# A change to a kernel

A Trainium2 kernel in Tile for eight cores. Each change is traced through the code before it is run; then its result is given, and at the end why.

## The inputs

From the reference program:

~~~python
kernel_name = 'mk_xattn_ffn_d1_seqx_r8_16c7c4'
~~~

The reference program's inputs, by name, type and shape, before any split over the cores:

~~~text
x: bfloat16 [4, 256, 256]
ctx_1024: bfloat16 [4, 256, 128]
L0_xattn_in_proj_w: bfloat16 [256, 128]
L0_xattn_conv_w: bfloat16 [256, 1, 4]
L0_xattn_conv_b: bfloat16 [256]
L0_xattn_x_proj_w: bfloat16 [40, 256]
L0_xattn_dt_proj_w: bfloat16 [256, 8]
L0_xattn_dt_proj_b: bfloat16 [256]
L0_xattn_A_log: bfloat16 [256, 16]
L0_xattn_D: bfloat16 [256]
L0_ffn_gate_w: bfloat16 [256, 16]
L0_ffn_expert_bias: bfloat16 [16]
L0_ffn_shared_gate_w: bfloat16 [256, 128]
L0_ffn_shared_up_w: bfloat16 [256, 128]
L0_ffn_shared_down_w: bfloat16 [128, 256]
L0_ffn_experts_gate_up: bfloat16 [16, 256, 256]
L0_ffn_experts_down: bfloat16 [16, 128, 256]
~~~

## The kernel

This version passes the check below.

~~~python
from concourse import bass, mybir
from concourse.libnrt import get_dma_mask_from_physical, PhysicalAddress, logical_to_physical_core_id
BF = mybir.dt.bfloat16
F32 = mybir.dt.float32
AF = mybir.ActivationFunctionType
OP = mybir.AluOpType
EN = mybir.EngineType
def input_shard_spec():
    b = ("core_a", "core_b")
    return {
        "x": (b, "hbm", None),
        "ctx_1024": (b, None, None),
        "L0_xattn_dt_proj_w": ("hbm", None),
        "L0_xattn_dt_proj_b": ("hbm",),
        "L0_xattn_A_log": ("hbm", None),
        "L0_xattn_D": ("hbm",),
    }
def _phys(rank_on_chip, arm):
    first = arm.logical - arm.logical % 8
    return logical_to_physical_core_id(first + rank_on_chip, arm.node_id_4 & 1, trn_type="TRN2")
def kernel(tc, ins, outs):
    nc = tc.nc
    out = outs[0]
    V, S, T, G = nc.vector, nc.scalar, nc.tensor, nc.gpsimd
    w = {k[3:]: v for k, v in ins.items() if k.startswith("L0_")}
    order = {EN.PE, EN.Activation, EN.DVE, EN.Pool, EN.SP}
    with (
        tc.sbuf_pool(name="sb", bufs=1) as P,
        tc.sbuf_pool(name="rot", bufs=3) as R,
        tc.psum_pool(name="psb", bufs=6) as PB,
        tc.psum_pool(name="psa", bufs=1) as PA,
        tc.manual_schedule(engines=order),
    ):
        def bank(shape, dtype=F32):
            return PB.tile(shape, dtype, name="bank", tag="b")
        idt = P.tile([128, 128], BF, name="idt")
        G.memset(idt[:], 1.0)
        G.affine_select(out=idt[:], in_=idt[:], compare_op=OP.is_equal, fill=0.0, base=0,
                        pattern=[[-1, 128]], channel_multiplier=1)
        X = P.tile([128, 2, 128], BF, name="X")
        GA = P.tile([128, 3, 256], BF, name="GA")
        GB = P.tile([128, 4, 256], BF, name="GB")
        junk = P.tile([128, 512], BF, name="junk")
        V.memset(junk[:], 0.0)
        V.memset(GA[:].bitcast(mybir.dt.uint32), 0)
        V.memset(GB[:].bitcast(mybir.dt.uint32), 0)
        xin = P.tile([128, 2, 260], BF, name="xin")
        V.memset(xin[:, :, 0:3], 0.0)
        dA = P.tile([128, 3, 2, 256], F32, name="dA")
        V.memset(dA[:, :, :, 0:1], 0.0)
        def dummy(n, width=512):
            t = bank([128, 512])
            for _ in range(n):
                T.matmul(t[:, 0:width], lhsT=junk[:, 0:128], rhs=junk[:, 0:width], start=True, stop=True)
        cw = P.tile([128, 2, 4], BF, name="cw")
        inp = P.tile([128, 2, 128], BF, name="inp")
        ctx = P.tile([128, 2, 128], BF, name="ctx")
        xp = P.tile([40, 256], BF, name="xp")
        x = P.tile([128, 256], BF, name="x")
        dtw = P.tile([128, 8], BF, name="dtw")
        cb = P.tile([128, 2], BF, name="cb")
        dtb = P.tile([128, 1], BF, name="dtb")
        alog = P.tile([16, 128], BF, name="alog")
        dsk = P.tile([128, 1], BF, name="dsk")
        gw = P.tile([128, 2, 16], BF, name="gw")
        eb = P.tile([128, 16], BF, name="eb")
        wgu = P.tile([128, 17, 2, 256], BF, name="wgu")
        wdn = P.tile([128, 17, 256], BF, name="wdn")
        nc.sync.dma_start(ctx[:], ins["ctx_1024"].rearrange("o (c p) m -> p (o c) m", p=128))
        S.dma_start(inp[:], w["xattn_in_proj_w"].rearrange("(c p) m -> p c m", p=128))
        S.preload_act_table_set("silu_and_others")
        nc.sync.dma_start(cw[:], w["xattn_conv_w"].rearrange("(c p) o k -> p c (o k)", p=128))
        nc.sync.dma_start(xp[:], w["xattn_x_proj_w"][:, :])
        nc.sync.dma_start(dtw[:], w["xattn_dt_proj_w"][:, :])
        nc.sync.dma_start(cb[:], w["xattn_conv_b"].rearrange("(c p) -> p c", p=128), allow_slow_non_contiguous=True)
        nc.sync.dma_start(x[:], ins["x"].rearrange("o p d -> p (o d)"))
        nc.sync.dma_start(dtb[:], w["xattn_dt_proj_b"].rearrange("(p o) -> p o", o=1))
        nc.sync.dma_start(alog[:], w["xattn_A_log"].rearrange("(g e) n -> g (e n)", e=8))
        nc.sync.dma_start(dsk[:], w["xattn_D"].rearrange("(p o) -> p o", o=1))
        nc.sync.dma_start(gw[:], w["ffn_gate_w"].rearrange("(c p) e -> p c e", p=128))
        nc.sync.dma_start(eb[:], w["ffn_expert_bias"][:].partition_broadcast(128))
        nc.sync.dma_start(wgu[:, 16, :, 0:128], w["ffn_shared_gate_w"].rearrange("(c p) j -> p c j", p=128))
        nc.sync.dma_start(wgu[:, 16, :, 128:256], w["ffn_shared_up_w"].rearrange("(c p) j -> p c j", p=128))
        for e in range(0, 16, 4):
            nc.sync.dma_start(wgu[:, e:e + 4], w["ffn_experts_gate_up"][e:e + 4].rearrange("e (c p) j -> p e c j", p=128))
        nc.sync.dma_start(wdn[:, 16], w["ffn_shared_down_w"][:, :])
        for e in range(0, 16, 8):
            nc.sync.dma_start(wdn[:, e:e + 8], w["ffn_experts_down"][e:e + 8].rearrange("e p d -> p e d"))
        with tc.collective(replica_groups=[list(range(8))], shared_outs=[X[:], GA[:], GB[:]], sems=3) as cc:
            s_x, s_a, s_b = cc.sems
            mh = P.tile([128, 1], F32, name="mh")
            G.memset(mh[:], -0.5)
            pid = V.partition_id()
            h = pid % 2
            dg = P.tile([128, 2, 4, 128], BF, name="dg")
            G.tensor_tensor(dg[:, 1], idt[:].unsqueeze(1).to_broadcast([128, 4, 128]),
                            cw[:, 1].unsqueeze(2).to_broadcast([128, 4, 128]), OP.mult)
            rep = P.tile([128, 16 * 8, 16], BF, name="rep")
            G.tensor_copy(rep[:], idt[:].unsqueeze(2).to_broadcast([128, 128, 16]))
            repf = rep[:].rearrange("p (g e) n -> p g (e n)", g=16)
            red = P.tile([128, 248], BF, name="red")
            G.memset(red[:], 1.0)
            G.affine_select(out=red[:], in_=red[:], compare_op=OP.is_ge, fill=0.0, base=16 * 120,
                            pattern=[[-16, 248]], channel_multiplier=1)
            G.affine_select(out=red[:], in_=red[:], compare_op=OP.is_ge, fill=0.0, base=-16 * 120 + 15,
                            pattern=[[16, 248]], channel_multiplier=-1)
            dD = P.tile([128, 128], BF, name="dD")
            G.tensor_tensor(dD[:], idt[:], dsk[:].to_broadcast([128, 128]), OP.mult)
            dummy(4)
            dummy(1, 128)
            psc = bank([128, 256], BF)
            for j in range(2):
                T.transpose(psc[:, j * 128:(j + 1) * 128], ctx[:, j], idt[:])
            dummy(1, 256)
            psi = bank([128, 256], BF)
            for j in range(2):
                T.transpose(psi[:, j * 128:(j + 1) * 128], inp[:, j], idt[:])
            cT = P.tile([128, 256], BF, name="cT")
            V.tensor_copy(cT[:], psc[:])
            iT = P.tile([128, 256], BF, name="iT")
            S.copy(iT[:], psi[:])
            cwf = P.tile([128, 4], F32, name="cwf")
            V.tensor_copy(cwf[:], cw[:, 0])
            for k in range(2):
                V.tensor_scalar(dg[:, 0, k], idt[:], cwf[:, k:k + 1], None, OP.mult)
            dummy(1)
            dummy(1, 128)
            pxi = []
            for c in range(2):
                pxi.append(bank([128, 256]))
                T.matmul(pxi[c][:], lhsT=iT[:, c * 128:(c + 1) * 128], rhs=cT[:], start=True, stop=True)
            S.copy(xin[:, 0, 3:259], pxi[0][:])
            for k in range(2, 4):
                V.tensor_scalar(dg[:, 0, k], idt[:], cwf[:, k:k + 1], None, OP.mult)
            V.tensor_copy(xin[:, 1, 3:259], pxi[1][:])
            pst = bank([128, 2, 48], BF)
            psd = bank([8, 128], BF)
            T.transpose(psd[:], dtw[:], idt[:])
            for j in range(2):
                T.transpose(pst[:, j, 0:40], xp[:, j * 128:(j + 1) * 128], idt[0:40, 0:40])
            psv = []
            for c in range(2):
                psv.append(bank([128, 256]))
                for k in range(4):
                    T.matmul(psv[c][:], lhsT=dg[:, c, k], rhs=xin[:, c, k:k + 256], start=(k == 0), stop=(k == 3))
                if c == 0:
                    dtT = P.tile([8, 128], BF, name="dtT")
                    V.tensor_copy(dtT[:], psd[:])
                    pxd = bank([128, 2, 128])
                    for j in range(2):
                        T.matmul(pxd[:, j], lhsT=xp[0:8, j * 128:(j + 1) * 128], rhs=dtT[:], start=True, stop=True)
            xBC = P.tile([128, 2, 2, 8, 16], BF, name="xBC")
            for c in range(2):
                V.tensor_copy(xBC[:, c, 0], pst[:, c, 8:24].unsqueeze(1).to_broadcast([128, 8, 16]))
            xdt = P.tile([128, 2, 128], BF, name="xdt")
            V.tensor_copy(xdt[:], pxd[:])
            for c in range(2):
                V.tensor_copy(xBC[:, c, 1], pst[:, c, 24:40].unsqueeze(1).to_broadcast([128, 8, 16]))
            st = P.tile([128, 6], F32, name="st")
            V.bn_stats(st[:], x[:])
            mv = P.tile([128, 2], F32, name="mv")
            V.bn_aggr(mv[:], st[:])
            zr = P.tile([128, 5], F32, name="zr")
            G.tensor_scalar(zr[:, 0:1], mv[:, 1:2], 1e-5, None, OP.add)
            G.tensor_tensor(zr[:, 1:2], zr[:, 0:1], mh[:], OP.pow)
            G.tensor_tensor(zr[:, 2:3], zr[:, 1:2], mv[:, 0:1], OP.mult)
            G.tensor_scalar(zr[:, 3:5], zr[:, 1:3], -1.0, None, OP.mult)
            u = P.tile([128, 2, 256], BF, name="u")
            for c in range(2):
                S.activation(u[:, c], psv[c][:], AF.Silu, bias=cb[:, c:c + 1])
            S.preload_act_table_set("natural_log_exp_and_others")
            psx = bank([128, 2, 128], BF)
            for c in range(2):
                T.transpose(psx[:, c], x[:, c * 128:(c + 1) * 128], idt[:])
            xT = P.tile([128, 2, 128], BF, name="xT")
            V.tensor_copy(xT[:], psx[:])
            psl = bank([128, 16], BF)
            T.transpose(psl[:], alog[:], idt[0:16, 0:16])
            psdt = bank([128, 256])
            for c in range(2):
                T.matmul(psdt[:], lhsT=xdt[:, c], rhs=u[:, c], start=(c == 0), stop=(c == 1))
            psBC = [bank([128, 256]) for _ in range(2)]
            for i in range(2):
                for c in range(2):
                    T.matmul(psBC[i][:], lhsT=xBC[:, c, i].rearrange("p e n -> p (e n)"), rhs=u[:, c],
                             start=(c == 0), stop=(c == 1))
            al = P.tile([128, 16], F32, name="al")
            V.tensor_copy(al[:], psl[:])
            uo = u[:, bass.ds(h, 1)].rearrange("p o l -> p (o l)")
            uown = P.tile([128, 256], BF, name="uown")
            V.tensor_copy(uown[:], uo)
            mn = P.tile([128, 256], F32, name="mn")
            V.tensor_scalar(mn[:], psdt[:], dtb[:], 40.0, OP.add, OP.min)
            vb = P.tile([128, 256], BF, name="vb")
            V.tensor_scalar(vb[:], psdt[:], dtb[:], None, OP.add)
            BC = P.tile([128, 2, 256], BF, name="BC")
            V.tensor_copy(BC[:, 0], psBC[0][:])
            V.tensor_copy(BC[:, 1], psBC[1][:])
            S.activation(mn[:], mn[:], AF.Exp)
            ea = P.tile([128, 16], F32, name="ea")
            S.activation(ea[:], al[:], AF.Exp)
            lnb = P.tile([128, 256], BF, name="lnb")
            S.activation(lnb[:], mn[:], AF.Ln, bias=1.0)
            nA = P.tile([128, 16], F32, name="nA")
            V.tensor_scalar(nA[:], ea[:], -1.0, None, OP.mult)
            dd = P.tile([128, 2, 256], BF, name="dd")
            V.tensor_tensor(dd[:, 0], vb[:], lnb[:], OP.max)
            V.tensor_tensor(dd[:, 1], dd[:, 0], uown[:], OP.mult)
            Md = P.tile([128, 2, 128], BF, name="Md")
            G.memset(Md[:, 1], -1.0 / 256.0)
            G.tensor_scalar(Md[:, 0], idt[:], -1.0 / 256.0, None, OP.add)
            onb = P.tile([128, 128], BF, name="onb")
            G.memset(onb[:], 1.0)
            gwh = P.tile([128, 2, 16], BF, name="gwh")
            G.tensor_scalar(gwh[:], gw[:], -0.5, None, OP.mult)
            ebf = P.tile([128, 16], F32, name="ebf")
            G.tensor_scalar(ebf[:], eb[:], 2.0, None, OP.mult)
            py = PA.tile([128, 256], F32, name="py", tag="acc")
            prs, scs, bus, sts = {}, {}, {}, {}
            def both(i):
                return BC[:, i].unsqueeze(1).to_broadcast([128, 2, 256])
            def do_rep(q):
                prs[q] = [bank([128, 2, 256]) for _ in range(2)]
                for i in range(2):
                    for j in range(2):
                        T.matmul(prs[q][i][:, j], lhsT=repf[:, 2 * q + j], rhs=dd[:, i], start=True, stop=True)
            def do_dur(q):
                dur = R.tile([128, 2, 256], BF, name="dur")
                S.copy(dur[:], prs[q][1][:])
                bus[q] = R.tile([128, 2, 256], BF, name="bu")
                G.tensor_tensor(bus[q][:], dur[:], both(0), OP.mult)
            def do_exp(q):
                for j in range(2):
                    S.activation(dA[:, q % 3, j, 1:256], prs[q][0][:, j, 1:256], AF.Exp,
                                 scale=nA[:, 2 * q + j:2 * q + j + 1])
            def do_scan(q):
                sts[q] = R.tile([128, 2, 256], BF, name="st_")
                V.tensor_tensor_scan(sts[q][:].rearrange("p j l -> p (j l)"),
                                     dA[:, q % 3].rearrange("p j l -> p (j l)"),
                                     bus[q][:].rearrange("p j l -> p (j l)"), 0.0, OP.mult, OP.add)
            on_pool = (5,)
            def do_c(q):
                scs[q] = R.tile([128, 2, 256], BF, name="sc_")
                (G if q in on_pool else V).tensor_tensor(scs[q][:], sts[q][:], both(1), OP.mult)
            def do_red(q):
                for j in range(2):
                    g = 2 * q + j
                    T.matmul(py[:], lhsT=red[:, 120 - 8 * g:248 - 8 * g], rhs=scs[q][:, j], start=False,
                             stop=(q == 7 and j == 1))
            do_rep(0)
            do_rep(1)
            do_exp(0)
            bus[0] = R.tile([128, 2, 256], BF, name="bu")
            V.tensor_tensor(bus[0][:], prs[0][1][:], both(0), OP.mult)
            T.matmul(py[:], lhsT=dD[:], rhs=uown[:], start=True, stop=False)
            do_dur(1)
            do_exp(1)
            do_rep(2)
            do_scan(0)
            do_c(0)
            dummy(1)
            pcm = PA.tile([128, 16], F32, name="pcm", tag="res")
            for c in range(2):
                T.matmul(pcm[:], lhsT=onb[:], rhs=gwh[:, c], start=(c == 0), stop=(c == 1))
            cm = P.tile([128, 16], F32, name="cm")
            zt = P.tile([128, 256], F32, name="zt")
            ze = P.tile([128, 256], F32, name="ze")
            sz = P.tile([128, 256], F32, name="sz")
            late = None
            for q in range(1, 8):
                if q + 1 < 8:
                    do_dur(q + 1)
                    do_exp(q + 1)
                if q == 3:
                    S.copy(cm[:], pcm[:])
                if q == 4:
                    S.activation(zt[:], x[:], AF.Identity, scale=zr[:, 1:2], bias=zr[:, 4:5])
                    S.activation(ze[:], x[:], AF.Exp, scale=zr[:, 3:4], bias=zr[:, 2:3])
                if q == 5:
                    S.activation(ze[:], ze[:], AF.Ln, bias=1.0)
                if q == 6:
                    S.activation(ze[:], ze[:], AF.Exp, scale=-1.0)
                    S.preload_act_table_set("silu_and_others")
                    G.tensor_tensor(sz[:], zt[:], ze[:], OP.mult)
                if q + 2 < 8:
                    do_rep(q + 2)
                if q < 4:
                    dummy(1)
                if q > 5:
                    dummy(2)
                do_scan(q)
                if q - 1 in on_pool:
                    do_c(q - 1)
                    late = q - 1
                    continue
                if q > 1:
                    do_c(q - 1)
                do_red(q - 1)
                if late is not None:
                    do_red(late)
                    late = None
            do_c(7)
            if late is not None:
                do_red(late)
            do_red(7)
            snd = P.tile([128, 128], BF, name="snd")
            oth = bass.ds((1 - h) * 128, 128)
            own = bass.ds(h * 128, 128)
            V.tensor_tensor(snd[:], py[:, oth], sz[:, oth], OP.mult)
            V.tensor_tensor(X[:, bass.ds(h, 1)].rearrange("p o l -> p (o l)"), py[:, own], sz[:, own], OP.mult)
            for arm in tc.SwitchCoreId([EN.Pool], n=512):
                me = arm.pa
                hh = me.phys & 1
                to = PhysicalAddress.from_phys(me.phys ^ 1)
                cc.remote_dma(X[:, hh], snd[:], remote_sem=s_x, pid=to.pnc, routing_id=to.rid,
                              dma_engine_mask=get_dma_mask_from_physical(me.phys, to.phys))
            px = bank([128, 2, 128])
            for c in range(2):
                for k in range(2):
                    T.matmul(px[:, c], lhsT=Md[:, c ^ k], rhs=xT[:, k], start=(c == 0 and k == 0), stop=False)
            pl = bank([128, 16])
            for k in range(2):
                T.matmul(pl[:], lhsT=xT[:, k], rhs=gwh[:, k], start=(k == 0), stop=False)
            x1 = PA.tile([128, 256], F32, name="x1", tag="res")
            T.matmul(x1[:], lhsT=idt[:], rhs=x[:], start=True, stop=False)
            dummy(3)
            cc.wait_inc(s_x, 16, acquire=[X[:]])
            for c in range(2):
                for k in range(2):
                    T.matmul(px[:, c], lhsT=Md[:, c ^ k], rhs=X[:, k], start=False, stop=(c == 1 and k == 1))
            for c in range(2):
                T.matmul(x1[:, c * 128:(c + 1) * 128], lhsT=X[:, c], rhs=idt[:], start=False, stop=(c == 1))
            for k in range(2):
                T.matmul(pl[:], lhsT=X[:, k], rhs=gwh[:, k], start=False, stop=(k == 1))
            xb = P.tile([128, 2, 128], BF, name="xb")
            S.copy(xb[:], px[:])
            st2 = P.tile([128, 6], F32, name="st2")
            V.bn_stats(st2[:], x1[:])
            mv2 = P.tile([128, 2], F32, name="mv2")
            V.bn_aggr(mv2[:], st2[:])
            r = P.tile([128, 2], F32, name="r")
            G.tensor_scalar(r[:, 0:1], mv2[:, 1:2], 1e-5, None, OP.add)
            G.tensor_tensor(r[:, 1:2], r[:, 0:1], mh[:], OP.pow)
            rr = r[:, 1:2]
            nl = P.tile([128, 16], F32, name="nl")
            V.scalar_tensor_tensor(nl[:], cm[:], mv2[:, 0:1], pl[:], OP.mult, OP.subtract)
            sg = P.tile([128, 16], F32, name="sg")
            S.activation(sg[:], nl[:], AF.Tanh, scale=rr)
            sel = P.tile([128, 16], F32, name="sel")
            m8 = P.tile([128, 8], F32, name="m8")
            cbu = P.tile([128, 16], F32, name="cbu")
            cs = P.tile([128, 1], F32, name="cs")
            cr = P.tile([128, 16], F32, name="cr")
            dgc = P.tile([128, 17, 128], BF, name="dgc")
            po = PA.tile([128, 256], F32, name="po", tag="acc")
            xs = P.tile([128, 256], F32, name="xs")
            units = [[e, e + 1] for e in range(0, 14, 2)] + [[14, 15], [16]]
            NU = len(units)
            pgs, sls, hss, hts = {}, {}, {}, {}
            def do_gu(i):
                es = units[i]
                n = len(es)
                pgs[i] = bank([128, 2, 256])
                for c in range(2):
                    T.matmul(pgs[i][:, 0:n], lhsT=xb[:, c], rhs=wgu[:, es[0]:es[0] + n, c],
                             start=(c == 0), stop=(c == 1))
            def do_silu(i):
                n = len(units[i])
                sls[i] = R.tile([128, 2, 128], BF, name="sl", bufs=5)
                S.activation(sls[i][:, 0:n], pgs[i][:, 0:n, 0:128], AF.Silu, scale=rr)
            def do_mul(i):
                n = len(units[i])
                hss[i] = R.tile([128, 2, 128], BF, name="hs", bufs=5)
                V.tensor_tensor(hss[i][:, 0:n], pgs[i][:, 0:n, 128:256], sls[i][:, 0:n], OP.mult)
            def do_tr(i):
                n = len(units[i])
                pt = bank([128, 2, 128])
                for k, e in enumerate(units[i]):
                    T.matmul(pt[:, k], lhsT=hss[i][:, k], rhs=dgc[:, e], start=True, stop=True)
                hts[i] = R.tile([128, 2, 128], BF, name="ht")
                if i == NU - 1:
                    V.tensor_copy(hts[i][:, 0:n], pt[:, 0:n])
                else:
                    S.copy(hts[i][:, 0:n], pt[:, 0:n])
            def do_down(i):
                for k, e in enumerate(units[i]):
                    T.matmul(po[:], lhsT=hts[i][:, k], rhs=wdn[:, e], start=(e == 0), stop=(e == 16))
            ahead = 5
            for i in range(ahead):
                do_gu(i)
                do_silu(i)
            V.tensor_tensor(sel[:], sg[:], ebf[:], OP.add)
            V.tensor_scalar(sg[:], sg[:], 0.5, 0.5, OP.mult, OP.add)
            V.max(m8[:], sel[:])
            V.scalar_tensor_tensor(cbu[:], sel[:], m8[:, 1:2], sg[:], OP.is_ge, OP.mult, accum_out=cs[:])
            do_mul(0)
            for e in range(6, 16, 2):
                G.tensor_tensor(dgc[:, e:e + 2], idt[:].unsqueeze(1).to_broadcast([128, 2, 128]),
                                cbu[:, e:e + 2].unsqueeze(2).to_broadcast([128, 2, 128]), OP.mult)
            for i in range(3):
                for e in units[i]:
                    V.tensor_scalar(dgc[:, e], idt[:], cbu[:, e:e + 1], None, OP.mult)
                do_mul(i + 1)
            V.tensor_scalar(cs[:], cs[:], 1e-20, None, OP.add)
            do_mul(4)
            V.tensor_scalar(dgc[:, 16], idt[:], cs[:], None, OP.mult)
            V.reciprocal(cr[:, 0:1], cs[:])
            V.tensor_tensor(cr[:, 1:2], cr[:, 0:1], rr, OP.mult)
            for i in range(NU + 2):
                if i < NU:
                    do_tr(i)
                if i == 0:
                    S.copy(xs[:], x1[:])
                if i + ahead < NU:
                    do_gu(i + ahead)
                    do_silu(i + ahead)
                    do_mul(i + ahead)
                if i >= 2:
                    do_down(i - 2)
            ob = P.tile([128, 256], BF, name="ob")
            V.scalar_tensor_tensor(ob[:], po[:], cr[:, 1:2], xs[:], OP.mult, OP.add)
            outv = out.rearrange("b (h p) d -> p (b h) d", p=128)
            for arm in tc.SwitchCoreId([EN.Pool], n=512):
                me, r_ = arm.pa, arm.logical % 8
                zero = _phys(0, arm)
                if r_:
                    to = PhysicalAddress.from_phys(zero)
                    cc.remote_dma(GA[:, r_ - 1] if r_ < 4 else GB[:, r_ - 4], ob[:],
                                  remote_sem=s_a if r_ < 4 else s_b, pid=to.pnc, routing_id=to.rid,
                                  dma_engine_mask=get_dma_mask_from_physical(me.phys, to.phys))
                else:
                    for rk, sem, buf in ((range(1, 4), s_a, GA), (range(4, 8), s_b, GB)):
                        total = sum(bin(get_dma_mask_from_physical(_phys(k, arm), me.phys)).count("1") for k in rk)
                        cc.wait_inc(sem, total, acquire=[buf[:]])
            S.dma_start(outv[:, 0], ob[:])
            S.dma_start(outv[:, 1:4], GA[:])
            nc.sync.dma_start(outv[:, 4:8], GB[:])
~~~

## The check

Each version is built for the chip and then run in the instruction-level simulator with its race detector on. The run must end, and the outputs must be finite and agree with the reference within bounds. A version can fail by a data race, a semaphore race, a deadlock, NaN or inf, wrong values, a read of memory that it has not written, or a refusal by the build. The simulator fills memory that was never written with NaN and refuses most reads of bytes that still belong to an earlier tile. Tile gives a tile its slot at its first write; tiles of one tag take their slots in the order in which the code first writes them, while other ready work may be reordered; a deadlock over slots is found when the kernel is built.

## Change 1, to the kernel above

~~~diff
--- before.py
+++ after.py
@@ -133,29 +133,15 @@
             for k in range(2, 4):
                 V.tensor_scalar(dg[:, 0, k], idt[:], cwf[:, k:k + 1], None, OP.mult)
             V.tensor_copy(xin[:, 1, 3:259], pxi[1][:])
-            pst = bank([128, 2, 48], BF)
             psd = bank([8, 128], BF)
             T.transpose(psd[:], dtw[:], idt[:])
-            for j in range(2):
-                T.transpose(pst[:, j, 0:40], xp[:, j * 128:(j + 1) * 128], idt[0:40, 0:40])
+            dtT = P.tile([8, 128], BF, name="dtT")
+            S.copy(dtT[:], psd[:])
             psv = []
             for c in range(2):
                 psv.append(bank([128, 256]))
                 for k in range(4):
                     T.matmul(psv[c][:], lhsT=dg[:, c, k], rhs=xin[:, c, k:k + 256], start=(k == 0), stop=(k == 3))
-                if c == 0:
-                    dtT = P.tile([8, 128], BF, name="dtT")
-                    V.tensor_copy(dtT[:], psd[:])
-                    pxd = bank([128, 2, 128])
-                    for j in range(2):
-                        T.matmul(pxd[:, j], lhsT=xp[0:8, j * 128:(j + 1) * 128], rhs=dtT[:], start=True, stop=True)
-            xBC = P.tile([128, 2, 2, 8, 16], BF, name="xBC")
-            for c in range(2):
-                V.tensor_copy(xBC[:, c, 0], pst[:, c, 8:24].unsqueeze(1).to_broadcast([128, 8, 16]))
-            xdt = P.tile([128, 2, 128], BF, name="xdt")
-            V.tensor_copy(xdt[:], pxd[:])
-            for c in range(2):
-                V.tensor_copy(xBC[:, c, 1], pst[:, c, 24:40].unsqueeze(1).to_broadcast([128, 8, 16]))
             st = P.tile([128, 6], F32, name="st")
             V.bn_stats(st[:], x[:])
             mv = P.tile([128, 2], F32, name="mv")
@@ -169,33 +155,45 @@
             for c in range(2):
                 S.activation(u[:, c], psv[c][:], AF.Silu, bias=cb[:, c:c + 1])
             S.preload_act_table_set("natural_log_exp_and_others")
-            psx = bank([128, 2, 128], BF)
-            for c in range(2):
-                T.transpose(psx[:, c], x[:, c * 128:(c + 1) * 128], idt[:])
-            xT = P.tile([128, 2, 128], BF, name="xT")
-            V.tensor_copy(xT[:], psx[:])
+            pxd = bank([128, 2, 128])
+            for j in range(2):
+                T.matmul(pxd[:, j], lhsT=xp[0:8, j * 128:(j + 1) * 128], rhs=dtT[:], start=True, stop=True)
+            pst = bank([128, 2, 48], BF)
+            for j in range(2):
+                T.transpose(pst[:, j, 0:40], xp[:, j * 128:(j + 1) * 128], idt[0:40, 0:40])
             psl = bank([128, 16], BF)
             T.transpose(psl[:], alog[:], idt[0:16, 0:16])
+            xdt = P.tile([128, 2, 128], BF, name="xdt")
+            V.tensor_copy(xdt[:], pxd[:])
+            xBC = P.tile([128, 2, 2, 8, 16], BF, name="xBC")
+            for c in range(2):
+                V.tensor_copy(xBC[:, c, 0], pst[:, c, 8:24].unsqueeze(1).to_broadcast([128, 8, 16]))
             psdt = bank([128, 256])
             for c in range(2):
                 T.matmul(psdt[:], lhsT=xdt[:, c], rhs=u[:, c], start=(c == 0), stop=(c == 1))
             psBC = [bank([128, 256]) for _ in range(2)]
-            for i in range(2):
+            def mmBC(i):
                 for c in range(2):
                     T.matmul(psBC[i][:], lhsT=xBC[:, c, i].rearrange("p e n -> p (e n)"), rhs=u[:, c],
                              start=(c == 0), stop=(c == 1))
+            mmBC(0)
+            psx = PA.tile([128, 2, 128], BF, name="psx", tag="res")
+            for c in range(2):
+                T.transpose(psx[:, c], x[:, c * 128:(c + 1) * 128], idt[:])
+            mn = P.tile([128, 256], F32, name="mn")
+            V.tensor_scalar(mn[:], psdt[:], dtb[:], 40.0, OP.add, OP.min)
             al = P.tile([128, 16], F32, name="al")
             V.tensor_copy(al[:], psl[:])
+            vb = P.tile([128, 256], BF, name="vb")
+            V.tensor_scalar(vb[:], psdt[:], dtb[:], None, OP.add)
+            for c in range(2):
+                V.tensor_copy(xBC[:, c, 1], pst[:, c, 24:40].unsqueeze(1).to_broadcast([128, 8, 16]))
+            mmBC(1)
             uo = u[:, bass.ds(h, 1)].rearrange("p o l -> p (o l)")
             uown = P.tile([128, 256], BF, name="uown")
             V.tensor_copy(uown[:], uo)
-            mn = P.tile([128, 256], F32, name="mn")
-            V.tensor_scalar(mn[:], psdt[:], dtb[:], 40.0, OP.add, OP.min)
-            vb = P.tile([128, 256], BF, name="vb")
-            V.tensor_scalar(vb[:], psdt[:], dtb[:], None, OP.add)
             BC = P.tile([128, 2, 256], BF, name="BC")
             V.tensor_copy(BC[:, 0], psBC[0][:])
-            V.tensor_copy(BC[:, 1], psBC[1][:])
             S.activation(mn[:], mn[:], AF.Exp)
             ea = P.tile([128, 16], F32, name="ea")
             S.activation(ea[:], al[:], AF.Exp)
@@ -206,6 +204,7 @@
             dd = P.tile([128, 2, 256], BF, name="dd")
             V.tensor_tensor(dd[:, 0], vb[:], lnb[:], OP.max)
             V.tensor_tensor(dd[:, 1], dd[:, 0], uown[:], OP.mult)
+            V.tensor_copy(BC[:, 1], psBC[1][:])
             Md = P.tile([128, 2, 128], BF, name="Md")
             G.memset(Md[:, 1], -1.0 / 256.0)
             G.tensor_scalar(Md[:, 0], idt[:], -1.0 / 256.0, None, OP.add)
@@ -227,7 +226,7 @@
             def do_dur(q):
                 dur = R.tile([128, 2, 256], BF, name="dur")
                 S.copy(dur[:], prs[q][1][:])
-                bus[q] = R.tile([128, 2, 256], BF, name="bu")
+                bus[q] = R.tile([128, 2, 256], BF, name="bu", bufs=4)
                 G.tensor_tensor(bus[q][:], dur[:], both(0), OP.mult)
             def do_exp(q):
                 for j in range(2):
@@ -250,18 +249,17 @@
             do_rep(0)
             do_rep(1)
             do_exp(0)
-            bus[0] = R.tile([128, 2, 256], BF, name="bu")
+            bus[0] = R.tile([128, 2, 256], BF, name="bu", bufs=4)
             V.tensor_tensor(bus[0][:], prs[0][1][:], both(0), OP.mult)
             T.matmul(py[:], lhsT=dD[:], rhs=uown[:], start=True, stop=False)
             do_dur(1)
             do_exp(1)
             do_rep(2)
+            do_dur(2)
             do_scan(0)
             do_c(0)
-            dummy(1)
-            pcm = PA.tile([128, 16], F32, name="pcm", tag="res")
-            for c in range(2):
-                T.matmul(pcm[:], lhsT=onb[:], rhs=gwh[:, c], start=(c == 0), stop=(c == 1))
+            do_rep(3)
+            xT = P.tile([128, 2, 128], BF, name="xT")
             cm = P.tile([128, 16], F32, name="cm")
             zt = P.tile([128, 256], F32, name="zt")
             ze = P.tile([128, 256], F32, name="ze")
@@ -269,9 +267,15 @@
             late = None
             for q in range(1, 8):
                 if q + 1 < 8:
-                    do_dur(q + 1)
                     do_exp(q + 1)
+                if q + 2 < 8:
+                    do_dur(q + 2)
                 if q == 3:
+                    S.copy(xT[:], psx[:])
+                    pcm = PA.tile([128, 16], F32, name="pcm", tag="res")
+                    for c in range(2):
+                        T.matmul(pcm[:], lhsT=onb[:], rhs=gwh[:, c], start=(c == 0), stop=(c == 1))
+                if q == 4:
                     S.copy(cm[:], pcm[:])
                 if q == 4:
                     S.activation(zt[:], x[:], AF.Identity, scale=zr[:, 1:2], bias=zr[:, 4:5])
@@ -282,11 +286,9 @@
                     S.activation(ze[:], ze[:], AF.Exp, scale=-1.0)
                     S.preload_act_table_set("silu_and_others")
                     G.tensor_tensor(sz[:], zt[:], ze[:], OP.mult)
-                if q + 2 < 8:
-                    do_rep(q + 2)
-                if q < 4:
-                    dummy(1)
-                if q > 5:
+                if q + 3 < 8:
+                    do_rep(q + 3)
+                if q > 4:
                     dummy(2)
                 do_scan(q)
                 if q - 1 in on_pool:
@@ -314,10 +316,10 @@
                 to = PhysicalAddress.from_phys(me.phys ^ 1)
                 cc.remote_dma(X[:, hh], snd[:], remote_sem=s_x, pid=to.pnc, routing_id=to.rid,
                               dma_engine_mask=get_dma_mask_from_physical(me.phys, to.phys))
-            px = bank([128, 2, 128])
+            px = [bank([128, 128]) for _ in range(2)]
             for c in range(2):
                 for k in range(2):
-                    T.matmul(px[:, c], lhsT=Md[:, c ^ k], rhs=xT[:, k], start=(c == 0 and k == 0), stop=False)
+                    T.matmul(px[c][:], lhsT=Md[:, c ^ k], rhs=xT[:, k], start=(k == 0), stop=False)
             pl = bank([128, 16])
             for k in range(2):
                 T.matmul(pl[:], lhsT=xT[:, k], rhs=gwh[:, k], start=(k == 0), stop=False)
@@ -327,13 +329,14 @@
             cc.wait_inc(s_x, 16, acquire=[X[:]])
             for c in range(2):
                 for k in range(2):
-                    T.matmul(px[:, c], lhsT=Md[:, c ^ k], rhs=X[:, k], start=False, stop=(c == 1 and k == 1))
+                    T.matmul(px[c][:], lhsT=Md[:, c ^ k], rhs=X[:, k], start=False, stop=(k == 1))
             for c in range(2):
                 T.matmul(x1[:, c * 128:(c + 1) * 128], lhsT=X[:, c], rhs=idt[:], start=False, stop=(c == 1))
             for k in range(2):
                 T.matmul(pl[:], lhsT=X[:, k], rhs=gwh[:, k], start=False, stop=(k == 1))
             xb = P.tile([128, 2, 128], BF, name="xb")
-            S.copy(xb[:], px[:])
+            V.tensor_copy(xb[:, 0], px[0][:])
+            S.copy(xb[:, 1], px[1][:])
             st2 = P.tile([128, 6], F32, name="st2")
             V.bn_stats(st2[:], x1[:])
             mv2 = P.tile([128, 2], F32, name="mv2")
~~~

### Trace

1. The diff, hunk by hunk.
- Front: `pst` and its transposes leave; `dtT` is now written by `S.copy(dtT[:], psd[:])`; the `pxd` work leaves the `psv` loop, and the `xBC` and `xdt` work leaves its place after that loop.
- Middle: `pxd`, `pst`, `psl`, `xdt` and `xBC` come after the Silu pair; `psBC` is filled by `mmBC(0)` and `mmBC(1)`; `psx` moves from tag "b" to PA tag "res"; `mn`, `vb`, `al` and `uown` are reordered on Vector; `BC[:, 1]` is copied after `dd`.
- Tag "bu" gets `bufs=4`, at both places.
- `do_dur` runs one trip earlier, `do_rep` one trip earlier; some `dummy` calls go.
- `xT` is copied by Scalar at q == 3, followed by `pcm` (tag "res"); `cm` is copied at q == 4.
- `px` becomes two banks; `xb` is copied half by Vector, half by Scalar.

2. Does each moved name have a writer before its first read? `dtT` is written from `psd`, which `T.transpose(psd[:], dtw[:], idt[:])` fills; `pxd` reads it later. `xdt` is copied from `pxd` before `psdt`. `xBC[:, c, 0]` is written for both c before `mmBC(0)`, `xBC[:, c, 1]` for both c before `mmBC(1)`. `pst[:, j, 0:40]` is written and only columns 8:40 are read. `uown` is written before `dd[:, 1]` and the `dD` matmul. `BC[:, 0]` precedes `bus[0]`; `BC[:, 1]` is first read by `do_c(0)`, after its copy. `xT` is declared before the loop, written at q == 3 and first read by the `px` matmuls after the loop. `cm` is written at q == 4 and read by `nl`. Nothing is read unwritten.

3. Tag "b" has six slots. First writes around the move run: `psd`, `psv0`, `psv1`, `pxd`, `pst`, `psl`, `psdt`, `psBC0`, `psBC1`. Can `psBC0` starve? When it is written, `pst`, `psl` and `psdt` may be live. `psv0` and `psv1` are freed by the two Silu activations, which need only `psv` and `cb`; `pxd` is freed by the `xdt` copy, which `psdt` already waits for. `psd` is freed by the Scalar copy standing ahead of the Silus. So `psBC0` and `psBC1` take the `psv` slots. If slots were handed out strictly in rotation, they would land on exactly those two as well. This closes.

4. Is there a cycle between Vector, Scalar and TensorE here? Vector order: `xdt`, `xBC` part 0, `mn`, `al`, `vb`, `xBC` part 1, `uown`, `BC[:, 0]`, later `dd`, then `BC[:, 1]`. `mn` waits for `psdt`, which needs `xdt` and `u`. TensorE then runs `mmBC(0)`, the `psx` transposes and `mmBC(1)`; the last waits for `xBC` part 1, which needs only `pst`. `dd` waits for `lnb` on Scalar, which waits for `mn`. `psBC1` is held until after `dd`, but nothing before `dd` needs its slot: `do_rep(0)` reads `dd` anyway. No cycle.

5. The scan loop's banks. `do_rep(0)`, `(1)`, `(2)` fill six slots. `do_rep(3)`, before the loop, needs the two of `prs[0]`: `do_exp(0)` and the Vector write of `bus[0]` both precede it in code and do not depend on it. q=1: `do_exp(2)`, `do_dur(3)`, then `do_rep(4)` on the slots of `prs[1]`, freed by `do_exp(1)` and `do_dur(1)`. q=3: `do_exp(4)`, `do_dur(5)` (rep 5 was issued at q=2), then `do_rep(6)` on the slots of `prs[3]`, freed by `do_exp(3)` at q=2 and `do_dur(3)` at q=1. q=4: `do_rep(7)` on those of `prs[4]`, already read. q=5: `do_exp(6)`, `do_dur(7)`, and `dummy(2)` takes one slot of `prs[5]`, read at q=4 and q=3. Each `do_dur(q + 2)` finds rep q+2 issued in the trip before. This closes.

6. The SBUF rings. "bu" with four slots: `bus[4]` is written at q=2 and needs `do_scan(0)`, issued before the loop; `bus[5]` at q=3 needs `do_scan(1)` from q=1; `bus[7]` at q=5 needs `do_scan(3)`. With three slots `bus[5]` would need `do_scan(2)`, also already issued, so four is comfortable. "dur" keeps three: `dur(5)` at q=3 needs the GpSimd product of q=2, whose slot was free. `dA`: `do_exp(q + 1)` at trip q overwrites the region of `do_scan(q - 2)`, which Vector reaches without that exp. At q=6 `do_c(5)` on GpSimd follows `bus[7]` and `sz`; `sz` waits for Scalar's `ze`, which follows `do_exp(7)`, waiting for `do_scan(4)` and for `prs[7]`, issued at q=4. One more "bu" slot is 1 KiB; a space sum is not needed.

7. Tag "res" has one slot, now shared by `psx`, `pcm` and `x1` in first-write order. `pcm` on TensorE waits for `S.copy(xT[:], psx[:])`. Could Scalar be stuck behind TensorE work issued after `pcm`? Ahead of that copy stand `do_exp(4)` and `do_dur(5)`: their inputs `prs[4]` and `prs[5]` are issued at q=1 and q=2, before `pcm`. `do_exp(4)` also waits for `do_scan(1)`, needing `bus[1]` and `do_exp(1)`. None lies after `pcm`. Then `x1` waits for `S.copy(cm[:], pcm[:])` at q == 4, issued long before. The closing line is the placement of the `xT` copy directly before `pcm`.

8. Does the shared "res" bank spoil accumulation bits? By the Trainium skill's PSUM page a `first_mm` matmul clears the bank's bits in its quadrants. `pcm` begins with `start=(c == 0)` and `x1` begins with a full 256-column `start=True`; `psx` only holds transposes. `py` sits in tag "acc", another bank, so its open group is untouched by `pcm` at q == 3.

9. `px` split. Each `px[c]` starts with `start=(k == 0)`, its own bank, and is added to later with `start=False, stop=(k == 1)`. Before, one start covered both halves in one bank; now each bank clears its own bits, so the second half no longer relies on the first's clear. Between the groups come `pl`, `x1` and `dummy(3)`, each in other banks. Values: the same four products per c. Then `xb[:, 0]` by Vector and `xb[:, 1]` by Scalar, from different banks, so the collision rule of that page is not touched.

10. Slots at the FFN: `px0`, `px1`, `pl` live, `dummy(3)` a fourth, freed by its own matmuls. `do_gu(0)` reads `xb`, so both `px` are freed. `do_gu(0..4)` take five, `pl` the sixth until `nl`; `nl` needs `mv2`, `cm` and `pl`, none behind a `do_gu`. `do_tr(0)` needs a slot from `pl` or `pgs[0]` via `do_mul(0)`, both free of it. Vector's queue holds `xb[:, 0]` first, before `bn_stats`, so no `do_mul` precedes it.

11. Operand legality. Scalar reads `psd`, `psx` and `px[1]` from PSUM and writes bf16 to SBUF, which the PSUM page allows. GpSimd gets no PSUM operand. Transposes write bf16 tiles with bf16 inputs, even widths. The Scalar copies need Copy in the active set; the activation page says copy stands in every set. `X`, `snd` and the semaphores are not altered.

12. Forecast. No fault was found. The riskiest access is `pcm` reusing the bank of `psx`, whose wait is met because `S.copy(xT[:], psx[:])` depends only on matmuls issued before `pcm`. The split `px` closes with its own `start=(k == 0)`. The change should pass.

Verdict before the run: it passes the check (chance of passing: 90 in 100).

### Result

The version passed the check.

## Why change 1 passed

A near version read memory that it had not written, or went out of bounds:

~~~text
concourse.bass_interp.WorkerFailure: Worker process crashed during simulation: 1 (exit code 1), 2 (exit code 1), 3 (exit code 1), 4 (exit code 1), 5 (exit code 1), 6 (exit code 1), 7 (exit code 1), 8 (exit code 1)
Worker 1 raised RuntimeError: Attempt to read data for sbuf tensor xBC_247 (id: 41) accessed memory that's uninitialized
(The other workers' errors are in this exception's `raised`, and on stderr.)
~~~

From that version to this one:

~~~diff
--- before.py
+++ after.py
@@ -173,8 +173,9 @@
                 T.matmul(psdt[:], lhsT=xdt[:, c], rhs=u[:, c], start=(c == 0), stop=(c == 1))
             psBC = [bank([128, 256]) for _ in range(2)]
-            for i in range(2):
+            def mmBC(i):
                 for c in range(2):
                     T.matmul(psBC[i][:], lhsT=xBC[:, c, i].rearrange("p e n -> p (e n)"), rhs=u[:, c],
                              start=(c == 0), stop=(c == 1))
+            mmBC(0)
             psx = PA.tile([128, 2, 128], BF, name="psx", tag="res")
             for c in range(2):
@@ -188,4 +189,5 @@
             for c in range(2):
                 V.tensor_copy(xBC[:, c, 1], pst[:, c, 24:40].unsqueeze(1).to_broadcast([128, 8, 16]))
+            mmBC(1)
             uo = u[:, bass.ds(h, 1)].rearrange("p o l -> p (o l)")
             uown = P.tile([128, 256], BF, name="uown")
~~~

The place where the change could most easily have broken is the split of the `xBC` fill. `xBC[:, c, 0]` is written before `psdt`, but `xBC[:, c, 1]` is now written much later, after `mn`, `al` and `vb`. The matmuls for `i = 1` read `xBC[:, c, 1]`, so they must be written after those copies. In the passing version `mmBC(0)` reads only `xBC[:, c, 0]`, and `mmBC(1)` stands after the loop with `V.tensor_copy(xBC[:, c, 1], ...)`.

The near version kept `for i in range(2):` at the place where `mmBC(0)` now stands. Its trip `i = 1` read `xBC[:, c, 1]` ahead of the copies in the code. Tile orders a read after the writes that the code puts before it, so no wait tied that read to the later copies. The message names the tensor, `xBC_247`, and says the bytes were uninitialized; it does not name the instruction, but the differing lines leave only the `i = 1` matmuls. The rule is the check's own: memory never written may as a rule not be read. The writer-before-reader order comes from the code.

The other reuse, tag "res", holds because `S.copy(xT[:], psx[:])` stands before `pcm`.

On a chip. No chip run of this version is shown, and a pass in the simulator leaves that open.

The trace in hindsight. The forecast was right. Step 2 decided it: "`xBC[:, c, 1]` for both c before `mmBC(1)`" is exactly the order that the near version lacked.

False steps:
- Step 5 says `dummy(2)` at q=5 "takes one slot of `prs[5]`, read at q=4 and q=3". By `do_rep` pairs on six slots, rep 5 uses the slots of rep 2, rep 6 those of rep 3 and rep 7 those of rep 4, so the next in turn is indeed `prs[5]`; its reads, `do_exp(5)` at q=4 and `do_dur(5)` at q=3, agree.

So that recount confirms it. Step 6 is wrong where it says that `dur(5)` at q=3 "needs the GpSimd product of q=2", if q is the trip as elsewhere in that step: trip q=2 makes `bus[4]` from `dur(4)`. With three slots `dur(5)` takes the slot of `dur(2)`, whose product `bus[2]` is issued by `do_dur(2)` before the loop, so the conclusion holds. Step 5's "issued in the trip before" is also loose for q=1, where rep 3 is issued before the loop. Step 3's slots rest partly on a guess about the rotation. The pass settles the doubts about deadlock over tags "b" and "res".

To carry over. When a tile's fill is split and part of it moved later, check that every matmul reading the moved part also moves behind it, including each trip of a loop that reads both parts.
